# A change to a kernel

A Trainium2 kernel in raw Bass. Each change is traced through the code before it is run; then its result is given, and at the end why.

## The inputs

The reference program's inputs, by name, type and shape:

~~~text
x: float32 [12500, 32]
src: int32 [412500]
dst: int32 [412500]
edge_type_86: int32 [412500]
L0_gnn_attn_w: float32 [64]
L1_gnn_weight: float32 [16, 32, 32]
L1_gnn_w_comp: float32 [86, 16]
L1_gnn_self_loop_weight: float32 [32, 32]
L1_gnn_A1_w: float32 [32, 32]
L1_gnn_A1_b: float32 [32]
L1_gnn_A2_w: float32 [32, 32]
L1_gnn_A2_b: float32 [32]
L1_gnn_rel_emb: float32 [86, 32]
~~~

## The kernel

This version passes the check below. Parts that the changes do not touch are left out, as marked.

~~~python
from contextlib import ExitStack
import concourse.bass as bass
from concourse import mybir
fp32 = mybir.dt.float32
bf16 = mybir.dt.bfloat16
fp16 = mybir.dt.float16
u32 = mybir.dt.uint32
ALU = mybir.AluOpType
ACT = mybir.ActivationFunctionType
AX = mybir.AxisListType
P = 128
N, D, E = 12500, 32, 412500
RELS, BASES = 86, 16
J = 98
NP = P * J
K = 62
GROUPS = 52
T = K * GROUPS
EP = P * T
EB = 512
NEB = EP // EB
SB = 14
SH = SB // 2
K1 = 24
# ... lines 25 to 30 stand in the diff
W0 = D + 2
R8 = 16
RP = -(-RELS // R8)
SLOTS = RP * R8
X1 = R8
M1 = X1 + 2 * D
W1 = M1 + R8 * D
STORED = (RP - 1) * W1 + M1 + (RELS - (RP - 1) * R8) * D
CN = 3 * D + SLOTS
CHUNKS = 7
TB = 3
JQ = J // CHUNKS
WC = RELS * D + CN
# ... lines 44 to 57 left out
assert 2 * (GROUPS - NB + 1) == J and PB == R8 and GROUPS1 % 2 == 0 and 0 < KT < K1
assert J == LOWS * (HIGHS - 1) + TALL and COLS0 % BATCH == 0 and 2 * BATCH <= PC - AHEAD0 + 1 and HIGHS <= R8
assert E <= EP and T * (P - 1) < E and N <= NP and EP % EB == 0 and J % SB == 0
class Order:
    def __init__(self, engine, sem):
        self.engine, self.sem, self.count = engine, sem, 0
    def done(self, ins):
        ins.then_inc(self.sem, 1)
        self.count += 1
        self.engine.wait_ge(self.sem, self.count)
def build(nc, x, src, dst, etype, attn_w, weight, w_comp, self_w, a1_w, a1_b, a2_w, a2_b, rel_emb, out):
    def dram(name, shape, dt=fp32):
        return nc.dram_tensor(name, shape, dt, kind="Internal").ap()
    src_d = dram("src_padded", (EP, 1), u32)
    row_d = dram("row_of_edge", (EP, 1), u32)
    rel_d = dram("relation_in_row", (EP, 1), u32)
    dst_d = dram("dst_float", (EP, 1))
    last_d = dram("last_dst_of_block", (NEB,))
    end_d = dram("end_of_partition", (1 + P,))
    feat0_d = dram("layer0_rows", (NP, F0))
    sdst_d = dram("dst_scores", (NP, 1))
    z0_d = dram("dst_score_at_starts", (EP, 1))
# ... lines 80 to 85 stand in the diff
        def sb(name, shape, dt=fp32):
            return ctx.enter_context(nc.sbuf_tensor(name, shape, dt))
        def sem(name):
            return ctx.enter_context(nc.semaphore(name))
# ... lines 90 to 92 left out
        agg = sb("aggregate_nodes", [P, J, W0])
        yhat = agg[:, :, :].rearrange("p j c -> p (j c)")[:, 0:J * D].rearrange("p (j c) -> p j c", c=D)
        shared = sb("weights_and_zeros", [P, WC + 3 * WC // 2 + K * D // 2])
        wall = shared[0:D + 1, 0:WC]
# ... lines 97 to 102 left out
        basis = shared[0:BASES, WC + WC // 2:WC + WC // 2 + D * D]
        comp_t = sb("w_comp_t", [BASES, RELS])
        rel_t = sb("rel_emb_t", [D, RELS])
        a1b = sb("a1_and_bias", [D, D + 1])
        wattn = sb("attention_weights", [P, 2 * D])
        ident = sb("identity", [P, P])
        nid_u = sb("node_id_u", [P, J], u32)
        nid = sb("node_id", [P, J])
        kcnt = sb("block_of_node", [P, J])
        kblk = sb("block_index", [P, J], u32)
# ... lines 113 to 118 left out
        scat = sb("start_index", [P, J], u32)
        last = sb("last_edge_index", [P, J], u32)
        idx = sb("edge_row_index", [P, NB, K], u32)
        one = sb("chunk_scalars", [P, 16])
        first_u = sb("first_dst_index", [P, 1], u32)
        cedge_u = sb("first_segment_end_index", [P, 1], u32)
        cbase_u = sb("chunk_base_u", [P, 1], u32)
        prev, cnt, full, thr, cbase, cedge, y0init, mnew, mcar, e1, e2, cneg = (one[:, i:i + 1] for i in range(12))
        ylast = sb("last_y_hat", [P, D])
        code_u = sb("code_u", [P, PC], u32)
        high_u = sb("high_u", [P, PC], u32)
        code = sb("code", [P, 2, PC], fp16)
        identh = sb("identity_h", [P, P], fp16)
        lowid_u = sb("low_id_u", [P, LOWS], u32)
# ... lines 133 to 138 stand in the diff
        cfix = sb("carry_fixed", [P, 2 * D])
        cnb = sb("carry_back", [P, 2, D + 1])
        LOW = 25800
# ... lines 142 to 144 left out
        def view(at, shape, dt=None):
# ... lines 146 to 159 left out
        def take(shape, dt=None):
            v = view(place_at[0], shape, dt)
            n = 1
            for size in shape:
                n *= size
            place_at[0] += n
            return v
        srci, eti, dsti, dstf = (view(i * T, [T], dt) for i, dt in enumerate((u32, u32, u32, None)))
# ... lines 168 to 171 left out
        par = view(4 * T + NEB, [T], u32)
        sq0 = sdst_e[:, 0:J * D].rearrange("p (j c) -> p j c", c=D)
        rowi = eti
# ... lines 175 to 178 left out
        feat0 = agg[:, :, :].rearrange("p j c -> p (j c)")[:, 0:J * F0].rearrange("p (j c) -> p j c", c=F0)
        r0 = take([K, W0])
        r0t = take([D + 1, K + 1])
        x0x = take([D + 1, K + 1])
        e0 = take([K])
        el0 = take([K])
        neg0 = take([K])
        tm0 = take([K])
        d0 = take([2 * K])
        m0 = take([2, K + 1])
        ct = take([3 * P])
        cy = take([P])
        cn = take([P])
        cd = take([2 * P])
        cf = take([P])
        onehot = [take([LOWS, BATCH * P // 2], bf16) for _ in range(2)]
        tparts = [take([LOWS, TW // 2], bf16) for _ in range(2)]
# ... lines 196 to 201 left out
        high0 = [spare0[:, i * PC * HIGHS:(i + 1) * PC * HIGHS].rearrange("p (k a) -> p k a", a=HIGHS) for i in range(2)]
        tab = agg[:, :, :].rearrange("p j c -> p (j c)")[:, 0:J * F0].rearrange("p (j c) -> p j c", c=F0)
        tb = view(0, [TB, RP, W1])
# ... lines 205 to 210 stand in the diff
        g1 = take([2, K1, W1])
        z1, r1, r1t, contx, r1t_tail, contx_tail = (
            shared[:, at:at + n].rearrange("p (a b) -> p a b", b=b) for at, n, b in (
                (0, K1 * D, D), (K1 * D, 2 * K1 * D, 2 * D), (3 * K1 * D, D * (K1 + 1), K1 + 1),
                (4 * K1 * D + D, D * (K1 + 1), K1 + 1), (5 * K1 * D + 2 * D, D * (KT + 1), KT + 1),
                (5 * K1 * D + KT * D + 3 * D, D * (KT + 1), KT + 1)))
        lg = take([K1])
        av = take([K1])
        spare = h[:, :, :].rearrange("p j c -> p (j c)")
        pr = spare[:, 0:K1 * (D + R8)].rearrange("p (k c) -> p k c", c=D + R8)
# ... lines 221 to 226 stand in the diff
        by_column = ps[:, 0:7, :].rearrange("p b c -> p (b c)")
        hrow = by_column[:, 0:T].bitcast(u32)
        z0p = by_column[:, 0:T]
# ... lines 230 to 232 left out
        codes = ps[:, 4, 0:BATCH * P // 2].bitcast(fp16)
        neg0p, slope0 = (ps[:, 5, i * K:(i + 1) * K] for i in range(2))
        sum0 = ps[:, 5, 2 * K:3 * K + 1]
        x0b = sum0[:, 1:]
        found = [ps[:, 6 + i, 0:HIGHS * FP] for i in range(2)]
        zp = ps[:, 0:2, :].rearrange("p b c -> p (b c)")[:, 0:D * (K1 + 1)].rearrange("p (c k) -> p c k", k=K1 + 1)
        msp = zp
        zp_tail = ps[:, 0:2, :].rearrange("p b c -> p (b c)")[:, 0:D * (KT + 1)].rearrange(
            "p (c k) -> p c k", k=KT + 1)
        relp = [ps[:, 4 + i, 0:K1] for i in range(2)]
        which = ps[:, 6, 0:K1 * R8].rearrange("p (k a) -> p k a", a=R8)
# ... lines 244 to 249 stand in the diff
        s_w = sem("s_w")
        s_pool_init = sem("s_pool_init")
        s_set = sem("s_set")
# ... lines 253 to 315 left out
        s_agg0 = [sem(f"s_agg0_{i}") for i in range(-(-(J - TB - 1) // (2 * TB)) + 1)]
        s_h1 = sem("s_h1")
# ... lines 318 to 323 left out
        s_pbank = sem("s_pbank")
        s_ev_act = sem("s_ev_act")
        s_ev_dve = sem("s_ev_dve")
# ... lines 327 to 332 stand in the diff
        s_g1 = [sem(f"s_g1_{i}") for i in range(2)]
        s_g1_free = sem("s_g1_free")
        s_z1 = sem("s_z1")
# ... lines 336 to 346 left out
        s_agg1 = [sem(f"s_agg1_{i}") for i in range(J // JQ)]
        s_out = sem("s_out")
        s_out_d = sem("s_out_d")
        STEP = 2 * TB
        ready = [0] + list(range(TB + 1, J - 1, STEP)) + [J]
        PARTS = len(ready) - 1
# ... lines 353 to 359 stand in the diff
        whole = P - 1
        cuts = [(0, 112), (112, 124), (124, 127)]
        e_rest, n_rest = E - whole * T, N - whole * J
# ... lines 363 to 370 left out
        def spread(ap, shape):
            return ap.unsqueeze(len(ap.shape)).to_broadcast(shape)
        block = ctx.enter_context(nc.Block())
        @block.sync
        def _(sp):
# ... lines 376 to 383 left out
            def load_edges(tile, ap, landed):
                ap = ap.bitcast(u32)
# ... lines 386 to 389 left out
            load_edges(srci, src, s_src_in)
# ... lines 391 to 393 left out
            load_edges(eti, etype, s_in)
            sp.wait_ge(s_src_in, 4 * 16)
            src_c = src_d.rearrange("(p t) c -> p (t c)", t=T)
            sp.dma_start(src_c, srci).then_inc(s_src_d, 16)
# ... lines 398 to 413 left out
            sp.dma_start(basis.rearrange("b (i o) -> b i o", o=D), weight).then_inc(s_w, 16)
# ... lines 415 to 420 left out
            sp.dma_start(wall[0:D, RELS * D + D:RELS * D + 2 * D], self_w).then_inc(s_w, 16)
            for i, (w, bias) in enumerate(((a1_w, a1_b), (a2_w, a2_b))):
# ... lines 423 to 425 left out
                sp.dma_start(wall[D:D + 1, at:at + D], bias.rearrange("(a b) -> a b", a=1)).then_inc(s_w, 16)
# ... lines 427 to 432 left out
            sp.dma_start(rel_d.rearrange("(p t) c -> p (t c)", t=T), par).then_inc(s_index_d, 16)
# ... lines 434 to 445 left out
            for i, part in enumerate((high, middle, low)):
                sp.dma_start(wbias[i:i + 1, :], part[D:D + 1, RELS * D:WC]).then_inc(s_wplaced, 16)
# ... lines 448 to 454 left out
            def store0(b, g, turn):
# ... lines 456 to 461 left out
                sp.dma_start(z1_h[:, bass.ds(g * 2, 2), :], zeros[:, :].unsqueeze(1).to_broadcast([P, 2, K * D // 2])) \
                    .then_inc(s_zero1_d, 16)
            t_j = table_d.rearrange("(p j r) c -> p j (r c)", j=J, r=RP)
            def clear_unused(g):
                sp.dma_start(t_j[:, bass.ds(g * 2, 2), STORED:RP * W1],
                             zeros[:, 0:RP * W1 - STORED].unsqueeze(1).to_broadcast([P, 2, RP * W1 - STORED])) \
                    .then_inc(s_zero1_d, 16)
            for it in range(0, QUADS - 1):
                for b in range(NB):
                    store0(b, NB * it + b, it + 1)
                    clear_unused(NB * it + b)
            for b in range(NB):
                store0(b, GROUPS - NB + b, QUADS)
                if b == 0:
                    clear_unused(GROUPS - NB)
# ... lines 477 to 483 stand in the diff
                             tb[:, b, :, :].rearrange("p r c -> p (r c)")[:, 0:STORED]).then_inc(s_tb[b], 16)
            store_table(0, 0)
            for it in range(0, (J - 1) // TB):
                for u in range(TB):
                    store_table((u + 1) % TB, TB * it + u + 1)
                    sp.wait_ge(s_tb[u], 16 * (it + 1))
                    sp.sem_inc(s_tb_free, 1)
            store_table((J - 1) % TB, J - 1)
            sp.dma_start(yhat_d.rearrange("(p j) c -> p j c", j=J), yhat).then_inc(s_yhat_d, 16)
# ... lines 493 to 499 stand in the diff
            def load1(at, k=K1):
                sp.dma_start(z1[:, 0:k, :], z1_c[:, bass.ds(at, k), :]).then_inc(s_z1, 16)
            def load_rel(b, at, k=K1):
# ... lines 503 to 508 left out
            load1(0)
            for b in range(2):
                load_rel(b, b * K1)
            for it in range(0, PAIRS1 - 1):
# ... lines 513 to 526 stand in the diff
            sp.wait_ge(s_zp, GROUPS1)
            load1(GROUPS1 * K1, KT)
            store1(1, GROUPS1 - 1, PAIRS1)
            store1(0, GROUPS1, PAIRS1 + 1, KT)
            stores = 0
            for q in range(J // JQ):
                sp.wait_ge(s_out, q + 1)
                at = slice(q * JQ, (q + 1) * JQ)
# ... lines 535 to 537 left out
                n = min(n_rest - q * JQ, JQ)
                if n > 0:
                    at = slice(q * JQ, q * JQ + n)
                    sp.dma_start(out[whole * J:N, :].rearrange("(p j) c -> p j c", p=1)[:, at, :],
                                 xt[whole:P, at, :]).then_inc(s_out_d, 16)
                    stores += 1
            sp.wait_ge(s_out_d, stores * 16)
            sp.wait_ge(s_zero1_d, ZEROED)
            sp.wait_ge(s_feat0_d, 16)
# ... lines 547 to 552 stand in the diff
                pool.indirect_dma_start(tile, None, table, bass.IndirectOffsetOnAxis(ap=index, axis=0)) \
                    .then_inc(done, 16)
            pool.iota(nid_u[:, :], [[1, J]], base=0, channel_multiplier=J).then_inc(s_pool_init, 1)
            pool.iota(cbase_u[:, :], [[0, 1]], base=0, channel_multiplier=T).then_inc(s_pool_init, 1)
            pool.iota(rel_u[:, :], [[1, R8]], base=0, channel_multiplier=0).then_inc(s_pool_init, 1)
            pool.iota(lowid_u[:, :], [[P, LOWS]], base=0, channel_multiplier=1).then_inc(s_pool_init, 1)
            pool.memset(ident[:, :], 0.0).then_inc(s_pool_init, 1)
            pool.wait_ge(s_pool_init, 5)
            pool.affine_select(out=ident[:, :], in_=ident[:, :], compare_op=ALU.not_equal, fill=1.0,
                               base=0, pattern=[[-1, P]], channel_multiplier=1).then_inc(s_pool_init, 1)
            pool.wait_ge(s_feat0_d, 16)
            def first0(b, lo=0, hi=K):
                pool.wait_ge(s_idx_first, 1)
                for k in range(lo, hi):
                    gather(g0[b][:, k, :], feat0_d, idx[:, b, k:k + 1], s_g0[b])
# ... lines 568 to 575 left out
            for j in range(J):
                if j % SH == 0 and j >= SB:
                    pool.wait_ge(s_blk_used, j // SH - 1)
                gather(blocks[:, j % SB, :], dst_b, kblk[:, j:j + 1], s_blk[j // SH % 2])
# ... lines 580 to 589 left out
            gather(y0init, sdst_d, first_u[:, 0:1], s_y0init)
# ... lines 591 to 593 left out
            for it in range(1, QUADS):
                for b in range(NB):
                    pool.wait_ge(s_idx0[b], 16 * it)
                    pool.wait_ge(s_g0_free, NB * it + b - 1)
                    pool.nop(nofuse=True)
                    for k in range(KP):
                        gather(g0[b][:, k, :], feat0_d, idx[:, b, k:k + 1], s_g0[b])
            def fix(rows, width, all_stored, groups, turn):
                pool.wait_ge(all_stored, groups + 1)
                gather(crow[:, 0:width], rows, cedge_u[:, 0:1], s_crow)
# ... lines 604 to 608 left out
            for j in range(AHEAD):
                gather(agg[:, j, :], r0_d, last[:, j:j + 1], s_agg0[part_of[j]])
            pool.wait_ge(s_zero1_d, ZEROED)
            for j in range(J):
                for i in range(j + AHEAD, min(j + AHEAD + 1, J)):
                    gather(agg[:, i, :], r0_d, last[:, i:i + 1], s_agg0[part_of[i]])
                pool.wait_ge(s_ev_act, 6 * j + 12)
# ... lines 616 to 626 stand in the diff
                    gather(ylast[:, :], yhat_d, first_u[:, 0:1], s_yinit)
            for it in range(1, PAIRS1):
                for b in range(2):
# ... lines 630 to 636 stand in the diff
            for k in range(KT):
                gather(g1[:, 0, k, :], table_d, idx[:, 0, k:k + 1], s_g1[0])
            fix(r1_d, 2 * D, s_r1_free, GROUPS1 + 1, 2)
            for j in range(J):
                gather(sums1[:, j, :], r1_d, last[:, j:j + 1], s_agg1[j // JQ])
        @block.scalar
        def _(act):
# ... lines 644 to 650 left out
            act.activation(dstf, dsti, ACT.Copy).then_inc(s_dstf, 1)
            act.wait_ge(s_pool_init, 6)
            act.activation(identb[:, :], ident[:, :], ACT.Copy).then_inc(s_identb, 1)
            act.wait_ge(s_wps, 1)
            per = 5
            for q in range(0, D, per):
                n = min(per, D - q)
                act.activation(wall[0:D, 0:RELS * D].rearrange("i (r o) -> i o r", o=D)[:, q:q + n, :],
                               ps[0:D, q // per, 0:n * RELS].rearrange("i (o r) -> i o r", r=RELS),
                               ACT.Copy).then_inc(s_wrel, 1)
            act.activation(wall[:, RELS * D + 3 * D:RELS * D + 3 * D + RELS], ps[0:D + 1, 6, 2 * RELS:3 * RELS], ACT.Copy).then_inc(s_wrel, 1)
            act.wait_ge(s_wrel, 8)
            act.wait_ge(s_w, 160)
            act.activation(rest, wall[:, :], ACT.Copy).then_inc(s_wrel, 1)
            act.wait_ge(s_wparts, 1)
            act.wait_ge(s_z0, 16)
            act.activation(z0p, z0, ACT.Copy).then_inc(s_z0p, 1)
            def soft0(g, u):
# ... lines 669 to 671 left out
                act.activation(x0x[:, :, 1:K + 1], d0[:, 0:K].unsqueeze(1).to_broadcast([P, D + 1, K]), ACT.Exp) \
                    .then_inc(s_x0, 1)
                act.wait_ge(s_r0_free, g + 1)
                act.activation(r0[:, :, D + 1], m0[:, b, 1:K + 1], ACT.Copy)
                act.wait_ge(s_scan0, g + 1)
                act.activation(r0[:, :, 0:D + 1], by_edge(r0t), ACT.Copy).then_inc(s_r0, 1)
            for it in range(0, QUADS - 1):
                for u in range(NB):
                    soft0(NB * it + u, u)
# ... lines 681 to 685 left out
            act.activation(one[:, 9:11], one[:, 9:11], ACT.Exp).then_inc(s_cex, 1)
            def root(c):
                at = slice(ready[c], ready[c + 1])
                act.wait_ge(s_sqrt_in, 1 + c)
                act.activation(rstd[:, at], small[:, at], ACT.Sqrt).then_inc(s_sqrt, 1)
            root(0)
            act.sem_inc(s_ev_act, 6)
            def take_transposed(b):
                act.activation(hT[:, b, :], ps[:, 7, 0:2 * P], ACT.Copy).then_inc(s_hT, 1)
            act.wait_ge(s_tp, 1)
            take_transposed(0)
            def slot(n, b):
                act.wait_ge(s_tp, n + 2)
                act.wait_ge(s_pnode, n + 1)
                take_transposed((b + 1) % TB)
                act.wait_ge(s_tb_free, n + 1)
                for q in (0, 2, 4):
                    act.wait_ge(s_pbank, 6 * n + q + 1)
                    act.activation(tb[:, b, q, M1:W1], ps[:, q, :], ACT.Copy).then_inc(s_ev_act, 1)
                act.wait_ge(s_pnode, n + 2)
                act.activation(tb[:, b, :, X1:M1], ps[:, 6, 0:2 * D].unsqueeze(1).to_broadcast([P, RP, 2 * D]),
                               ACT.Copy).then_inc(s_ev_act, 1)
                act.activation(tb[:, b, :, 0:X1], ps[:, 6, 3 * D:CN].rearrange("p (r a) -> p r a", a=R8),
                               ACT.Copy).then_inc(s_ev_act, 1)
# ... lines 710 to 719 stand in the diff
                        slot(cols[c] + TB * it + u, u)
                for u in range(count % TB):
                    slot(cols[c] + count // TB * TB + u, u)
            def relation(b, turn, k=K1):
                act.wait_ge(s_rel[b], 16 * turn)
                act.activation(relp[b][:, 0:k], rel[:, b, 0:k], ACT.Copy)
            def y_starts(g, k=K1, same=contx, y=zp):
                act.activation(same[:, :, 1:], cont[:, bass.ds(g * K1, k)].unsqueeze(1).to_broadcast([P, D, k]),
                               ACT.Copy)
# ... lines 729 to 748 stand in the diff
            edges1(GROUPS1 - 2, 0, PAIRS1)
            edges1(GROUPS1 - 1, 1, PAIRS1 + 1, k_next=KT, same=contx_tail, y=zp_tail)
            edges1(GROUPS1, 0, None, KT, r1t_tail)
        @block.tensor
        def _(pe):
# ... lines 754 to 756 left out
            for q in range(D):
                nc.tensor.matmul(ps[0:D, q // 5, q % 5 * RELS:(q % 5 + 1) * RELS], bas[:, :, q], comp_t[:, :],
                                 start=True, stop=True)
            nc.tensor.matmul(ps[0:D + 1, 6, 2 * RELS:3 * RELS], a1b[:, :], rel_t[:, :], start=True, stop=True) \
                .then_inc(s_wps, 1)
            pe.wait_ge(s_pool_init, 6)
            def spell(n):
                pe.wait_ge(s_code, (n * BATCH + BATCH - 1) // PC + 1)
                for c in range(BATCH):
                    g, i = divmod(n * BATCH + c, PC)
                    ins = nc.tensor.transpose(codes[:, c * P:(c + 1) * P],
                                              code[:, g % 2, i:i + 1].to_broadcast([P, P]), identh[:, :])
# ... lines 769 to 797 left out
            pe.wait_ge(s_h1, 1)
            pe.wait_ge(s_identb, 1)
            pe.wait_ge(s_wplaced, 9 * 16)
            def transpose_slot(n):
                parts = hsp[:, bass.ds(n, 1), :].rearrange("p a c -> p (a c)")
                for i in range(2):
                    ins = nc.tensor.matmul(ps[:, 7, i * P:(i + 1) * P], parts[:, i * P:(i + 1) * P], identb[:, :],
# ... lines 805 to 808 left out
            def slot(n, b):
# ... lines 810 to 812 left out
                for q in range(6):
# ... lines 814 to 817 left out
                    wide = min(PB, RELS - q * PB) * D
                    at = slice(q * 512, q * 512 + wide)
                    nc.tensor.matmul(ps[:, q, 0:wide], hT[:, b, 0:P], wa[:, at], start=True, stop=False)
                    nc.tensor.matmul(ps[:, q, 0:wide], hT[:, b, P:2 * P], wb[:, at], start=False, stop=True) \
                        .then_inc(s_pbank, 1)
                pe.wait_ge(s_ev_act, 6 * n + 6)
                at = slice(RELS * D, WC)
                nc.tensor.matmul(ps[:, 6, 0:CN], hT[:, b, 0:P], wa[:, at], start=True, stop=False)
                nc.tensor.matmul(ps[:, 6, 0:CN], hT[:, b, P:2 * P], wb[:, at], start=False, stop=False)
                nc.tensor.matmul(ps[:, 6, 0:CN], ones3[:, :], wbias[:, :], start=False, stop=True) \
                    .then_inc(s_pnode, 1)
            for c in range(PARTS):
                pe.wait_ge(s_h1, c + 1)
                count = cols[c + 1] - cols[c]
                for it in range(0, count // TB):
                    for u in range(TB):
# ... lines 834 to 839 stand in the diff
            ins.then_inc(s_ct, 1)
            pe.wait_ge(s_cback, 2)
            nc.tensor.transpose(ps[:, 1, 0:D], cn1[0:D, :], ident[0:D, 0:D]).then_inc(s_cb, 1)
        @block.vector
        def _(v):
# ... lines 845 to 848 left out
            v.memset(srci[:, pad:T], 0)
            v.memset(eti[:, pad:T], 0)
            v.memset(prev, -1.0)
            v.memset(dsti[:, pad:T], NP - 1).then_inc(s_set, 1)
            v.memset(zeros[:, :], 0.0)
            v.memset(ones3[:, :], 1.0)
            v.memset(wall[:, RELS * D + 3 * D + RELS:WC], 0.0)
            v.memset(wall[D:D + 1, RELS * D + D:RELS * D + 2 * D], 0.0)
            v.memset(wall[D:D + 1, 0:RELS * D], 0.0).then_inc(s_set, 1)
# ... lines 858 to 860 left out
            v.tensor_copy(lowid[:, :], lowid_u[:, :])
            done(v.tensor_copy(cbase, cbase_u[:, :]))
            roots = [0]
            def layer_norm(at, count, xc, sq, to):
                sm, wide = small[:, at], [P, count, D]
                done(v.tensor_reduce(sm, xt[:, at, :], AX.X, ALU.add))
                done(v.tensor_scalar(sm, sm, -1.0 / D, None, ALU.mult))
                done(v.tensor_tensor(xc, xt[:, at, :], spread(sm, wide), ALU.add))
                done(v.tensor_tensor(sq, xc, xc, ALU.mult))
                done(v.tensor_reduce(sm, sq, AX.X, ALU.add))
                v.tensor_scalar(sm, sm, 1.0 / D, EPS, ALU.mult, ALU.add).then_inc(s_sqrt_in, 1)
# ... lines 872 to 874 left out
                return v.scalar_tensor_tensor(out=to, in0=xc, scalar=0.0, in1=spread(sm, wide), op0=ALU.max,
                                              op1=ALU.mult)
            v.wait_ge(s_x, 5 * 16)
            h0 = feat0[:, :, H0:H0 + D]
            for at in halves:
                done(v.tensor_reduce(small[:, at], xt[:, at, :], AX.X, ALU.add))
                done(v.tensor_scalar(small[:, at], small[:, at], -1.0 / D, None, ALU.mult))
                v.tensor_tensor(h0[:, at, :], xt[:, at, :], spread(small[:, at], [P, J // 2, D]), ALU.add) \
                    .then_inc(s_centered, 1)
            for i, at in enumerate(halves):
                v.wait_ge(s_sq, i + 1)
                done(v.tensor_reduce(small[:, at], sq0[:, at, :], AX.X, ALU.add))
                v.tensor_scalar(small[:, at], small[:, at], 1.0 / D, EPS, ALU.mult, ALU.add).then_inc(s_var, 1)
            for i, at in enumerate(halves):
                v.wait_ge(s_std, i + 1)
                done(v.reciprocal(small[:, at], rstd[:, at]))
                done(v.scalar_tensor_tensor(out=h0[:, at, :], in0=h0[:, at, :], scalar=0.0,
# ... lines 892 to 897 stand in the diff
            weighted(0)
            v.tensor_reduce(feat0[:, :, S0], sq0, AX.X, ALU.add).then_inc(s_feat0, 1)
            v.wait_ge(s_feat0, 1)
            weighted(1)
            v.tensor_reduce(small[:, :], sq0, AX.X, ALU.add).then_inc(s_sdst, 1)
            v.wait_ge(s_sdst, 1)
            v.wait_ge(s_in, 8 * 16)
# ... lines 905 to 910 stand in the diff
            done(v.tensor_copy(nidp, nid[:, :]))
            v.wait_ge(s_samples, 16)
            for j in range(J):
# ... lines 914 to 919 left out
            v.tensor_tensor(cont[:, 1:T], dstf[:, 1:T], dstf[:, 0:T - 1], ALU.is_equal)
            done(v.tensor_scalar(junk, dstf, dstf[:, 0:1], None, ALU.is_equal, ALU.add, accum_out=cnt))
            v.wait_ge(s_prev, 16)
            done(v.tensor_tensor(cont[:, 0:1], dstf[:, 0:1], prev, ALU.is_equal))
            v.tensor_scalar(full, cnt, float(T), None, ALU.is_equal)
            done(v.tensor_tensor(cedge, cbase, cnt, ALU.add))
            v.tensor_tensor(thr, full, cont[:, 0:1], ALU.mult)
            done(v.tensor_scalar(cedge_u[:, :], cedge, -1.0, None, ALU.add))
            for q in range(J // SH):
                v.wait_ge(s_blk[q % 2], 16 * SH * (q // 2 + 1))
                at, half = slice(q * SH, (q + 1) * SH), q % 2 * SH
# ... lines 931 to 933 left out
                done(v.tensor_reduce(ccnt[:, at], le, AX.X, ALU.add))
            v.scalar_tensor_tensor(out=end[:, :], in0=kcnt[:, :], scalar=float(EB), in1=ccnt[:, :], op0=ALU.mult,
                                   op1=ALU.add).then_inc(s_end, 1)
            v.wait_ge(s_end, 1)
            def starts(at):
                done(v.tensor_tensor(nonempty[:, at], start[:, at], end[:, at], ALU.is_lt))
                done(v.tensor_scalar(kcnt[:, at], nonempty[:, at], -FAR, FAR, ALU.mult, ALU.add))
                v.tensor_tensor(scat[:, at], start[:, at], kcnt[:, at], ALU.add).then_inc(s_nodeidx, 1)
            done(v.tensor_copy(start[:, 1:J], end[:, 0:J - 1]))
            starts(slice(1, J))
            v.wait_ge(s_start, 16)
            done(v.tensor_scalar(last[:, :], end[:, :], -1.0, 0.0, ALU.add, ALU.max))
# ... lines 946 to 951 stand in the diff
            done(v.tensor_tensor(rest, rest, wb[0:D + 1, :], ALU.subtract))
            v.tensor_copy(wlow[:, :], rest).then_inc(s_wparts, 1)
            v.wait_ge(s_wparts, 1)
# ... lines 955 to 957 left out
            v.tensor_tensor_scan(sdst_e[:, 0:T], cont[:, :], z0p, y0init, ALU.mult, ALU.add).then_inc(s_sde, 1)
# ... lines 959 to 965 left out
            def scores0(g):
                u, b, at = g % NB, g % 2, bass.ds(g * K, K)
                done(v.tensor_scalar(neg0p, cont[:, at], BIG, -BIG, ALU.mult, ALU.add))
# ... lines 969 to 973 left out
                done(v.tensor_scalar(slope0, e0, SLOPE, None, ALU.mult))
# ... lines 975 to 980 left out
            def weigh0(g):
                v.wait_ge(s_x0, g + 1)
                v.tensor_tensor(by_edge(b0t), g0[g % NB][:, :, H0:H0 + D], spread(x0b, [P, K, D]), ALU.mult) \
# ... lines 984 to 1006 left out
            def pick(g, i):
# ... lines 1008 to 1010 left out
                v.tensor_tensor(picked[col % 2].rearrange("p c a -> p a c"), found[col % 2].rearrange("p (a c) -> p a c", c=FP),
                                spread(high0[g % 2][:, i, :], wide), ALU.mult).then_inc(s_picked, 1)
# ... lines 1013 to 1030 left out
            v.tensor_copy(identh[:, :], ident[:, :]).then_inc(s_parts0, 1)
# ... lines 1032 to 1055 left out
            v.tensor_scalar(cin[:, 2, :], thr.to_broadcast([P, F]), BIG, -BIG, ALU.mult, ALU.add).then_inc(s_cin, 1)
# ... lines 1057 to 1079 left out
            done(v.tensor_scalar(crow[:, 0:F], crow[:, 0:F], e1, None, ALU.mult))
            v.tensor_copy(cfix[:, F:F + 1], mnew)
            v.scalar_tensor_tensor(out=cfix[:, 0:F], in0=cnb[:, 0, :], scalar=e2, in1=crow[:, 0:F], op0=ALU.mult,
# ... lines 1083 to 1085 left out
            def finish(q):
                at, count = slice(ready[q], ready[q + 1]), ready[q + 1] - ready[q]
                wide = [P, count, D]
                xc, sq = centered[:, 0:count, :], squares[:, 0:count, :]
                v.wait_ge(s_agg0[q], 16 * count)
                done(v.reciprocal(small[:, at], agg[:, at, D]))
                done(v.tensor_tensor(small[:, at], small[:, at], nonempty[:, at], ALU.mult))
                done(v.tensor_tensor(sq, agg[:, at, 0:D], spread(small[:, at], wide), ALU.mult))
                done(v.tensor_tensor(xt[:, at, :], xt[:, at, :], sq, ALU.add))
                done(layer_norm(at, count, xc, sq, h[:, at, :]))
                blocks8 = hsp[:, at, :].rearrange("p j (a c) -> p j a c", c=D)
                def place(first, copies, part):
                    return v.tensor_copy(blocks8[:, :, first:first + copies, :],
                                         part.unsqueeze(2).to_broadcast([P, count, copies, D]))
                done(place(0, 3, h[:, at, :]))
                done(v.tensor_tensor(xc, h[:, at, :], blocks8[:, :, 0, :], ALU.subtract))
                done(place(3, 3, xc))
                done(v.tensor_tensor(sq, xc, blocks8[:, :, 3, :], ALU.subtract))
                place(6, 2, sq).then_inc(s_h1, 1)
                v.wait_ge(s_h1, q + 1)
            finish(0)
            v.memset(one[:, 13:14], 0.0).then_inc(s_tb_free, TB)
            v.memset(one[:, 14:15], 0.0).then_inc(s_ev_dve, 3)
            def slot(n, b):
                v.wait_ge(s_tb_free, n + 1)
                for q in (1, 3, 5):
                    wide = min(PB, RELS - q * PB) * D
# ... lines 1113 to 1135 stand in the diff
                v.wait_ge(s_z1_used, g + 1)
                v.tensor_copy(ylast[:, :], y[:, :, k])
                v.tensor_tensor(which[:, 0:k, :], spread(relp[b][:, 0:k], [P, k, R8]),
                                slots[:, :].unsqueeze(1).to_broadcast([P, k, R8]), ALU.is_equal)
# ... lines 1140 to 1145 stand in the diff
                done(v.tensor_tensor(part[:, :, 0:D], rows[:, :, X1:X1 + D], by_edge(y), ALU.mult))
                v.tensor_reduce(lg[:, 0:k], part, AX.X, ALU.add).then_inc(s_lg, 1)
                v.tensor_copy(y[:, :, 0], r1t[:, :, K1])
                for i in range(4):
                    half = (R8 >> (i + 1)) * D
                    v.nop(nofuse=True)
                    done(v.copy_predicated(rows[:, :, M1:M1 + half], spread(bits[i][:, 0:k], [P, k, half]),
                                           rows[:, :, M1 + half:M1 + 2 * half]))
                v.wait_ge(s_th, g + 1)
                done(v.tensor_scalar(avp[:, 0:k], th[:, 0:k], 0.0, None, ALU.max))
                v.wait_ge(s_self, g + 1)
                v.tensor_tensor(by_edge(y), rows[:, :, M1:M1 + D], spread(avp[:, 0:k], [P, k, D]), ALU.mult) \
                    .then_inc(s_g1_free, 1)
# ... lines 1159 to 1169 stand in the diff
            v.wait_ge(s_ct, 2)
            done(v.tensor_copy(ct1[0:D, :], ps[0:D, 0, 0:2 * P]))
            v.tensor_tensor_scan(cn1[0:D, 1:P], ct1[0:D, P:P + C], ct1[0:D, 0:C], 0.0, ALU.mult, ALU.add) \
                .then_inc(s_cback, 1)
            v.wait_ge(s_cb, 2)
            done(v.tensor_copy(cnb[:, 0, 0:D], ps[:, 1, 0:D]))
            v.wait_ge(s_crow, 32)
            v.tensor_copy(cfix[:, D:2 * D], crow[:, D:2 * D])
            v.scalar_tensor_tensor(out=cfix[:, 0:D], in0=cnb[:, 0, 0:D], scalar=cont[:, 0:1], in1=crow[:, 0:D],
                                   op0=ALU.mult, op1=ALU.add).then_inc(s_cfix, 1)
            for q in range(J // JQ):
                at = slice(q * JQ, (q + 1) * JQ)
                v.wait_ge(s_agg1[q], 16 * JQ)
                total = sums1[:, at, 0:D]
                done(v.tensor_tensor(total, total, sums1[:, at, D:2 * D], ALU.add))
                done(v.tensor_tensor(total, total, spread(nonempty[:, at], [P, JQ, D]), ALU.mult))
# ... lines 1186 to 1203 left out
~~~

## The check

Each version is built for the chip and then run in the instruction-level simulator with its race detector on. The run must end, and the outputs must be finite and agree with the reference within bounds. A version can fail by a data race, a semaphore race, a deadlock, NaN or inf, wrong values, a read of memory that it has not written, or a refusal by the build. The simulator fills memory that was never written with NaN and refuses most reads of bytes that still belong to an earlier tile.

## Change 1, to the kernel above

~~~diff
--- before.py
+++ after.py
@@ -25,6 +25,7 @@
 GROUPS1 = T // K1
 PAIRS1 = GROUPS1 // 2
 KT = T - GROUPS1 * K1
+KG = K1 - 1
 NB = 4
 QUADS = GROUPS // NB
 F0 = D + 1
@@ -80,6 +81,8 @@
     r0_d = dram("layer0_scans", (EP, W0))
     table_d = dram("layer1_rows", (NP * RP, W1))
     yhat_d = dram("y_hat", (NP, D))
+    h1_d = dram("h1_rows", (NP, D))
+    xb_d = dram("h1_of_built_edges", (P * GROUPS1, D))
     z1_d = dram("y_hat_at_starts", (EP, D))
     r1_d = dram("layer1_scans", (EP, 2 * D))
     with ExitStack() as ctx:
@@ -133,6 +136,9 @@
         lowid = sb("low_id", [P, LOWS])
         rel_u = sb("slot_u", [P, R8], u32)
         slots = sb("slot", [P, R8])
+        src_b = sb("src_of_built_edges", [P, GROUPS1], u32)
+        code_b = sb("relation_of_built_edges", [P, GROUPS1], fp16)
+        wn = sb("node_weights", [D + 1, 2 * D])
         rel = sb("relation_of_edge", [P, 2, K1], u32)
         crow = sb("carry_row", [P, 2 * D])
         cin = sb("carry_in", [P, 3, D + 1])
@@ -205,6 +211,7 @@
         place_at[0] = TB * RP * W1
         hsp = take([J + 1, P], bf16)
         hT = take([TB, P], bf16)
+        x1s = take([GROUPS1, D])
         centered = zeros[:, 0:JQ * D].rearrange("p (j c) -> p j c", c=D)
         squares = zeros[:, JQ * D:2 * JQ * D].rearrange("p (j c) -> p j c", c=D)
         place_at[0] = 0
@@ -221,6 +228,16 @@
         ct1 = spare[:, K1 * (D + R8):K1 * (D + R8) + 2 * P]
         cn1 = spare[:, K1 * (D + R8) + 2 * P:K1 * (D + R8) + 3 * P]
         sums1 = view(0, [J, 2 * D])
+        built = agg[:, :, :].rearrange("p j c -> p (j c)")
+        wbas = built[0:D, 0:BASES * D]
+        wrel = built[0:RELS, BASES * D:BASES * D + BASES + D]
+        at_x = BASES * D + BASES + D
+        xT = built[0:D + 1, at_x:at_x + P]
+        which_r = built[0:RELS, at_x + P:at_x + 2 * P]
+        by_base = built[:, at_x + 2 * P:at_x + 2 * P + BASES * D].rearrange("p (o b) -> p o b", b=BASES)
+        at_x += 2 * P + BASES * D
+        by_rel = built[:, at_x:at_x + D]
+        xb = built[:, at_x + D:at_x + 3 * D].rearrange("p (a c) -> p a c", c=D)
         ps = ctx.enter_context(nc.psum_tensor("ps", [P, 8, 512], fp32))
         counted = ps[:, 6:8, :].rearrange("p b c -> p (b c)")[:, 0:NEB]
         nidp = ps[:, 7, 512 - J:512]
@@ -244,6 +261,13 @@
         bits = [ps[:, 6, K1 * R8 + i * K1:K1 * R8 + (i + 1) * K1].bitcast(u32) for i in range(4)]
         avp = ps[:, 7, K1:2 * K1]
         th = ps[:, 7, 0:K1]
+        based = ps[:, 2, 0:BASES * D]
+        codes_r = ps[0:RELS, 2, 0:P // 2].bitcast(fp16)
+        codes_rp = ps[:, 2, 0:P // 2].bitcast(fp16)
+        xTp = ps[0:D, 3, 0:P]
+        noded = ps[:, 3, P:P + 2 * D]
+        comp_e = ps[:, 3, P + 2 * D:P + 2 * D + BASES]
+        rel_e = ps[:, 3, P + 2 * D + BASES:P + 3 * D + BASES]
         s_in = sem("s_in")
         s_src_in = sem("s_src_in")
         s_x = sem("s_x")
@@ -327,6 +351,17 @@
         s_tb = [sem(f"s_tb{i}") for i in range(TB)]
         s_tb_free = sem("s_tb_free")
         s_yhat_d = sem("s_yhat_d")
+        s_h1_d = sem("s_h1_d")
+        s_x1 = sem("s_x1")
+        s_xb_d = sem("s_xb_d")
+        s_xb = [sem(f"s_xb{i}") for i in range(2)]
+        s_we = sem("s_we")
+        s_bt = sem("s_bt")
+        s_xT = sem("s_xT")
+        s_which_r = sem("s_which_r")
+        s_based = sem("s_based")
+        s_fill = sem("s_fill")
+        s_built = sem("s_built")
         s_z1_d = sem("s_z1_d")
         s_yinit = sem("s_yinit")
         s_idx1 = [sem(f"s_idx1_{i}") for i in range(2)]
@@ -353,7 +388,10 @@
         part_of = [q for q in range(PARTS) for _ in range(ready[q], ready[q + 1])]
         cols = [0] + [r - 1 for r in ready[1:-1]] + [J]
         assert all(c % TB == 0 for c in cols[:-1]) and max(b - a for a, b in zip(ready, ready[1:])) <= JQ
-        AHEAD = 2 * JQ
+        AHEAD = J
+        upto = [min(2 * c, PARTS - 1) for c in range(PARTS)]
+        whole_h1 = next(c for c in range(PARTS) if upto[c] == PARTS - 1) + 1
+        EACH = -(-GROUPS1 // (J - cols[whole_h1]))
         ZEROED = 16 * (GROUPS + J // 2)
         INDEX, START = 10, 10
         halves = [slice(0, J // 2), slice(J // 2, J)]
@@ -477,7 +515,14 @@
             for b in range(2):
                 sp.wait_ge(s_g0[b], 16 * (K + KP * (QUADS - 1)))
                 sp.dma_start(idx[:, b, 0:K1], row_c[:, b * K1:(b + 1) * K1]).then_inc(s_idx1[b], 16)
+            def store_h1(c):
+                first = 0 if c == 1 else ready[upto[c - 2] + 1]
+                sp.wait_ge(s_h1, upto[c - 1] + 1)
+                at = slice(first, ready[upto[c - 1] + 1])
+                sp.dma_start(h1_d.rearrange("(p j) c -> p j c", j=J)[:, at, :], h[:, at, :]).then_inc(s_h1_d, 16)
             def store_table(b, n):
+                if n in cols[1:whole_h1 + 1]:
+                    store_h1(cols.index(n))
                 sp.wait_ge(s_ev_act, 6 * n + 12)
                 sp.wait_ge(s_ev_dve, 3 * n + 6)
                 sp.dma_start(t_j[:, bass.ds(n, 1), 0:STORED].rearrange("p a c -> p (a c)"),
@@ -493,7 +538,19 @@
             for b in range(TB):
                 sp.wait_ge(s_tb[b], 16 * len(range(b, J, TB)))
             sp.sem_inc(s_tb_free, 1)
+            sp.wait_ge(s_x1, 16 * GROUPS1)
+            xb_c = xb_d.rearrange("(p g) c -> p g c", g=GROUPS1)
+            sp.dma_start(xb_c, x1s).then_inc(s_xb_d, 16)
             sp.wait_ge(s_z1_d, 16 * J)
+            sp.wait_ge(s_yhat_d, 16)
+            sp.dma_start(wbas.rearrange("i (b o) -> i b o", o=D), weight.rearrange("b i o -> i b o")).then_inc(s_we, 16)
+            sp.dma_start(wrel[:, 0:BASES], w_comp).then_inc(s_we, 16)
+            sp.dma_start(wrel[:, BASES:BASES + D], rel_emb).then_inc(s_we, 16)
+            sp.wait_ge(s_xb_d, 16)
+            def load_x(g):
+                sp.dma_start(xb[:, g % 2, :], xb_c[:, g, :]).then_inc(s_xb[g % 2], 16)
+            load_x(0)
+            load_x(1)
             z1_c = z1_d.rearrange("(p t) c -> p t c", t=T)
             rel_c = rel_d.rearrange("(p t) c -> p (t c)", t=T)
             r1_c = r1_d.rearrange("(p t) c -> p t c", t=T)
@@ -513,14 +570,16 @@
                 for b in range(2):
                     sp.wait_ge(s_zp, 2 * it + b + 1)
                     load1((2 * it + b + 1) * K1)
-                    sp.wait_ge(s_g1[b], 16 * K1 * (it + 1))
+                    sp.wait_ge(s_g1[b], 16 * KG * (it + 1))
                     sp.dma_start(idx[:, b, 0:K1], row_c[:, bass.ds((2 * it + b + 2) * K1, K1)]) \
                         .then_inc(s_idx1[b], 16)
                     store1(b, 2 * it + b, it + 1)
                     load_rel(b, (2 * it + b + 2) * K1)
+                    sp.wait_ge(s_bt, 2 * it + b + 1)
+                    load_x(2 * it + b + 2)
             sp.wait_ge(s_zp, GROUPS1 - 1)
             load1((GROUPS1 - 1) * K1)
-            sp.wait_ge(s_g1[0], 16 * K1 * PAIRS1)
+            sp.wait_ge(s_g1[0], 16 * KG * PAIRS1)
             sp.dma_start(idx[:, 0, 0:KT], row_c[:, GROUPS1 * K1:T]).then_inc(s_idx1[0], 16)
             store1(0, GROUPS1 - 2, PAIRS1)
             load_rel(0, GROUPS1 * K1, KT)
@@ -547,6 +606,7 @@
             sp.wait_ge(s_sdst_d, 16)
             sp.wait_ge(s_yhat_d, 16)
             sp.wait_ge(s_cfix_d, 32)
+            sp.wait_ge(s_h1_d, 16 * whole_h1)
         @block.gpsimd
         def _(pool):
             def gather(tile, table, index, done):
@@ -616,11 +676,17 @@
                 pool.indirect_dma_start(z1_d, bass.IndirectOffsetOnAxis(ap=scat[:, j:j + 1], axis=0),
                                         yhat[:, j, :], None, bounds_check=EP - 1, oob_is_err=False) \
                     .then_inc(s_z1_d, 16)
+                if j >= cols[whole_h1]:
+                    pool.wait_ge(s_h1_d, 16 * whole_h1)
+                    for g in range((j - cols[whole_h1]) * EACH, min((j - cols[whole_h1] + 1) * EACH, GROUPS1)):
+                        gather(x1s[:, g, :], h1_d, src_b[:, g:g + 1], s_x1)
             pool.wait_ge(s_tb_free, J + TB - 1)
             for b in range(2):
                 pool.wait_ge(s_idx1[b], 16)
                 pool.wait_ge(s_g1_free, b + 1)
-                for k in range(K1):
+                if b == 1:
+                    pool.wait_ge(s_xb_d, 16)
+                for k in range(KG):
                     gather(g1[:, b, k, :], table_d, idx[:, b, k:k + 1], s_g1[b])
                 if b == 0:
                     pool.wait_ge(s_yhat_d, 16)
@@ -630,7 +696,7 @@
                     pool.wait_ge(s_idx1[b], 16 * (it + 1))
                     pool.wait_ge(s_g1_free, 2 * it + b + 1)
                     pool.nop(nofuse=True)
-                    for k in range(K1):
+                    for k in range(KG):
                         gather(g1[:, b, k, :], table_d, idx[:, b, k:k + 1], s_g1[b])
             pool.wait_ge(s_idx1[0], 16 * (PAIRS1 + 1))
             pool.wait_ge(s_g1_free, GROUPS1 + 1)
@@ -710,10 +776,8 @@
                 act.activation(yhat[:, bass.ds(n, 1), :].rearrange("p a c -> p (a c)"), ps[:, 6, 2 * D:3 * D],
                                ACT.Copy).then_inc(s_ev_act, 1)
             for c in range(PARTS):
-                if c == 1:
-                    root(1)
-                if 1 <= c < PARTS - 1:
-                    root(c + 1)
+                for q in range(upto[c - 1] + 1, upto[c] + 1) if c > 0 else ():
+                    root(q)
                 count = cols[c + 1] - cols[c]
                 for it in range(0, count // TB):
                     for u in range(TB):
@@ -729,20 +793,34 @@
                 act.activation(y[:, :, 0], ylast[:, :], ACT.Copy)
                 act.wait_ge(s_z1, 16 * (g + 1))
                 act.activation(by_edge(y), z1[:, 0:k, :], ACT.Copy).then_inc(s_zp, 1)
+            def turn_x(g):
+                act.wait_ge(s_bt, g + 1)
+                act.activation(xT[0:D, :], xTp, ACT.Copy).then_inc(s_xT, 1)
+            def fill(g):
+                act.wait_ge(s_based, g + 1)
+                act.wait_ge(s_g1_free, g + 1)
+                act.activation(g1[:, g % 2, KG, X1:M1], noded, ACT.Copy).then_inc(s_fill, 1)
             def edges1(g, b, turn, k=K1, scanned=r1t, k_next=K1, same=contx, y=zp):
+                if g + 1 < GROUPS1:
+                    turn_x(g + 1)
                 act.wait_ge(s_lg, g + 1)
                 act.activation(th[:, 0:k], lg[:, 0:k], ACT.Tanh, scale=float(D) ** -0.5).then_inc(s_th, 1)
                 act.wait_ge(s_r1_free, g + 1)
                 act.activation(r1[:, 0:k, D:2 * D], g1[:, b, 0:k, X1 + D:M1], ACT.Copy).then_inc(s_self, 1)
                 if turn is not None:
                     relation(1 - b, turn, k_next)
+                if g + 1 < GROUPS1:
+                    fill(g + 1)
                 act.wait_ge(s_scan1, g + 1)
                 if turn is not None:
                     y_starts(g + 1, k_next, same, y)
                 act.activation(r1[:, 0:k, 0:D], by_edge(scanned), ACT.Copy).then_inc(s_r1, 1)
             act.wait_ge(s_yl, 1)
+            act.wait_ge(s_tb_free, J + TB - 1)
             relation(0, 1)
             y_starts(0)
+            turn_x(0)
+            fill(0)
             for it in range(0, PAIRS1 - 1):
                 edges1(2 * it, 0, it + 1)
                 edges1(2 * it + 1, 1, it + 2)
@@ -834,6 +912,21 @@
                         slot(cols[c] + TB * it + u, u)
                 for u in range(count % TB):
                     slot(cols[c] + count // TB * TB + u, u)
+            def base(g):
+                pe.wait_ge(s_xb[g % 2], 16 * (g // 2 + 1))
+                if g > 0:
+                    pe.wait_ge(s_built, g)
+                nc.tensor.transpose(xTp, xb[:, g % 2, :], ident[:, :])
+                nc.tensor.transpose(codes_rp, code_b[:, g:g + 1].to_broadcast([P, P]), identh[:, :]).then_inc(s_bt, 1)
+                pe.wait_ge(s_xT, g + 1)
+                pe.wait_ge(s_which_r, g + 1)
+                nc.tensor.matmul(based, xT[0:D, :], wbas.rearrange("i (b o) -> i o b", o=D), start=True, stop=True)
+                nc.tensor.matmul(noded, xT[:, :], wn[:, :], start=True, stop=True)
+                nc.tensor.matmul(ps[:, 3, P + 2 * D:P + 3 * D + BASES], which_r, wrel, start=True, stop=True) \
+                    .then_inc(s_based, 1)
+            pe.wait_ge(s_we, 48)
+            for g in range(GROUPS1):
+                base(g)
             pe.wait_ge(s_cin, 2)
             for i in range(2):
                 ins = nc.tensor.transpose(ps[0:D, 0, i * P:(i + 1) * P], cin[:, i, 0:D], ident[:, :])
@@ -892,6 +985,8 @@
                                             in1=spread(small[:, at], [P, J // 2, D]), op0=ALU.max, op1=ALU.mult))
             v.wait_ge(s_src_in, 4 * 16)
             v.tensor_copy(idx[:, :, :].rearrange("p b k -> p (b k)"), srci[:, 0:NB * K]).then_inc(s_idx_first, 1)
+            built_at = slice(KG, GROUPS1 * K1, K1)
+            v.tensor_copy(src_b[:, :], srci[:, built_at])
             def weighted(half):
                 w = wattn[:, half * D:(half + 1) * D].unsqueeze(1).to_broadcast([P, J, D])
                 done(v.tensor_tensor(sq0, h0, w, ALU.mult))
@@ -905,6 +1000,8 @@
             v.wait_ge(s_src_d, 16)
             done(v.tensor_scalar(hrow, eti, 4, None, ALU.logical_shift_right))
             done(v.scalar_tensor_tensor(out=par, in0=hrow, scalar=-float(R8), in1=eti, op0=ALU.mult, op1=ALU.add))
+            v.tensor_copy(code_b[:, :], eti[:, built_at])
+            done(v.memset(par[:, built_at], 0))
             v.scalar_tensor_tensor(out=rowi, in0=srci, scalar=float(RP), in1=hrow, op0=ALU.mult, op1=ALU.add) \
                 .then_inc(s_row, 1)
             v.wait_ge(s_row, 1)
@@ -946,6 +1043,7 @@
             starts(slice(0, 1))
             v.wait_ge(s_w, 160)
             v.wait_ge(s_wrel, 9)
+            v.tensor_copy(wn[:, :], wall[:, RELS * D:RELS * D + 2 * D])
             done(v.tensor_copy(wa[0:D + 1, :], rest))
             done(v.tensor_tensor(rest, rest, wa[0:D + 1, :], ALU.subtract))
             done(v.tensor_copy(wb[0:D + 1, :], rest))
@@ -1113,23 +1211,36 @@
                     v.wait_ge(s_pbank, 6 * n + q + 1)
                     v.tensor_copy(tb[:, b, q, M1:M1 + wide], ps[:, q, 0:wide]).then_inc(s_ev_dve, 1)
             for c in range(PARTS):
-                if c == 1:
-                    finish(1)
-                if 1 <= c < PARTS - 1:
-                    finish(c + 1)
+                for q in range(upto[c - 1] + 1, upto[c] + 1) if c > 0 else ():
+                    finish(q)
                 count = cols[c + 1] - cols[c]
                 for it in range(0, count // TB):
                     for u in range(TB):
                         slot(cols[c] + TB * it + u, u)
                 for u in range(count % TB):
                     slot(cols[c] + count // TB * TB + u, u)
-            v.memset(one[:, 15:16], 0.0).then_inc(s_g1_free, 2)
+            v.wait_ge(s_tb_free, J + TB - 1)
+            v.memset(g1[:, :, KG, 0:X1], 0.0)
+            v.wait_ge(s_z1_d, 16 * J)
+            v.wait_ge(s_yhat_d, 16)
+            v.memset(xT[D:D + 1, :], 1.0).then_inc(s_g1_free, 2)
             v.wait_ge(s_yinit, 16)
             v.memset(contx_tail[:, :, 0:1], 0.0)
             v.memset(contx[:, :, 0:1], 0.0).then_inc(s_yl, 1)
             v.memset(r1t[:, :, K1:K1 + 1], 0.0).then_inc(s_r1_free, 1)
             v.wait_ge(s_r1_free, 1)
             v.wait_ge(s_g1_free, 2)
+            def mark_relation(g):
+                v.wait_ge(s_bt, g + 1)
+                v.tensor_scalar(which_r, codes_r, lowid[0:RELS, 0:1], None, ALU.is_equal).then_inc(s_which_r, 1)
+            def build_row(g):
+                v.wait_ge(s_fill, g + 1)
+                v.tensor_tensor(by_base, based.rearrange("p (o b) -> p o b", b=BASES),
+                                comp_e.unsqueeze(1).to_broadcast([P, D, BASES]), ALU.mult)
+                done(v.tensor_tensor(by_rel, noded[:, 0:D], rel_e, ALU.mult))
+                v.tensor_reduce(g1[:, g % 2, KG, M1:M1 + D], by_base, AX.X, ALU.add)
+                v.tensor_reduce(g1[:, g % 2, KG, 0:1], by_rel, AX.X, ALU.add).then_inc(s_built, 1)
+                v.wait_ge(s_built, g + 1)
             def messages(g, b, landed, k=K1, y=zp, same=contx, scanned=r1t):
                 v.wait_ge(s_zp, g + 1)
                 v.tensor_tensor_scan(flat(y), flat(same), flat(y), 0.0, ALU.mult, ALU.add).then_inc(s_z1_used, 1)
@@ -1140,6 +1251,8 @@
                 for i in range(3):
                     v.tensor_scalar(bits[i][:, 0:k], rel[:, b, 0:k], R8 >> (i + 1), None, ALU.bitwise_and)
                 done(v.tensor_scalar(bits[3][:, 0:k], rel[:, b, 0:k], 1, None, ALU.bitwise_and))
+                if g + 1 < GROUPS1:
+                    mark_relation(g + 1)
                 v.wait_ge(s_g1[b], landed)
                 rows, part = g1[:, b, 0:k, :], pr[:, 0:k, :]
                 v.tensor_tensor(part[:, :, D:D + R8], rows[:, :, 0:X1], which[:, 0:k, :], ALU.mult)
@@ -1159,11 +1272,15 @@
                 v.wait_ge(s_g1_free, g + 3)
                 v.tensor_tensor_scan(flat(scanned), flat(same), flat(y), 0.0, ALU.mult, ALU.add).then_inc(s_scan1, 1)
                 v.wait_ge(s_scan1, g + 1)
+                if g + 1 < GROUPS1:
+                    build_row(g + 1)
                 v.wait_ge(s_r1, g + 1)
+            mark_relation(0)
+            build_row(0)
             for it in range(0, PAIRS1):
                 for b in range(2):
-                    messages(2 * it + b, b, 16 * K1 * (it + 1))
-            messages(GROUPS1, 0, 16 * (K1 * PAIRS1 + KT), KT, zp_tail, contx_tail, r1t_tail)
+                    messages(2 * it + b, b, 16 * KG * (it + 1))
+            messages(GROUPS1, 0, 16 * (KG * PAIRS1 + KT), KT, zp_tail, contx_tail, r1t_tail)
             v.tensor_copy(cin[:, 0, 0:D], r1t_tail[:, :, KT])
             v.tensor_copy(cin[:, 1, 0:D], thr.to_broadcast([P, D])).then_inc(s_cin, 1)
             v.memset(cn1[0:D, 0:1], 0.0)
~~~

### Trace

1. The hunks, in order.
- `KG = K1 - 1`: 23 gathered rows per layer-1 group, with the 24th built.
- DRAM `h1_d` and `xb_d`; SBUF `src_b`, `code_b` and `wn`.
- `x1s = take([GROUPS1, D])` after `hsp` and `hT`.
- Views of `agg`: `wbas`, `wrel`, `xT`, `which_r`, `by_base`, `by_rel`, `xb`.
- PSUM views in banks 2 and 3, and eleven semaphore names (`s_xb` a pair).
- `AHEAD = J`, `upto`, `whole_h1`, `EACH`.
- SP: `store_h1`, the store of `x1s`, weight loads, `load_x`, and s_g1 counts with KG.
- Pool: gathers into `x1s`, a wait on `s_xb_d` for b == 1, and KG gathers.
- ACT: new root order, `turn_x`, `fill`. PE: `base`.
- DVE: copies to `src_b`, `code_b` and `wn`, zeroed `par`, new finish order, memsets, `mark_relation`, `build_row`.

2. Constants. T = 62*52 = 3224, GROUPS1 = 134, PAIRS1 = 67, KT = 8. RP = 6, M1 = 80, W1 = 592. `ready` = 0, 4, 10, ..., 94, 98, so PARTS = 17. `cols` = 0, 3, 9, ..., 93, 98. `upto` = 0, 2, 4, ..., 16 at c = 8, so `whole_h1` = 9 and cols[9] = 51. EACH = ceil(134/47) = 3, which covers 141 places. The last x1s gathers are issued at j = 95 (g = 132, 133).

3. Finish order. At c = 1 DVE runs finish(1) and finish(2), and ACT runs root(1) and root(2). At c = 8 both run 15 and 16. The orders match. PE waits `s_h1` at c+1, which is never above upto[c]+1. Could a finish lack its gathers? Pool now issues all 98 before its `s_zero1_d` wait, with one semaphore per part. The later Pool range starts at j+98 and is empty. yhat slot n occupies words 32n to 32n+31 of agg, within rows up to n (34 words each), already consumed by a finish. This closes.

4. `store_h1`. c = 1 stores columns 0:4 after s_h1 1. c = 2 stores 4:16 after s_h1 3. c = 9 ends at ready[17] = 98 after s_h1 17. Nine DMAs give 144, and Pool waits for the full 144 at j = 51. SP reaches n = 51 after ev_act 318 and ev_dve 159. Its store_h1 is issued before those waits and DVE is already past finish(16), so there is no cycle.

5. Placement of `x1s`. The cursor starts at TB*RP*W1 = 3*6*592 = 10656 words. `hsp` adds 99*128 = 12672, giving 23328. `hT` adds 384, giving 23712. The size accounting is in words: `take` adds the product of the shape, while slot code uses `hT[:, b, P:2 * P]`, hence 256 bf16 in 128 words. `x1s` adds 134*32 = 4288, so it is words 23712 to 27999. The body of `view` is left out, but `g1 = take([2, K1, W1])` after `place_at[0] = 0` spans 0 to 28415 through the same function, so x1s adds no size beyond it.

6. Who touches the overlap? g1[:, 1] is words 14208 to 28415, so x1s lies wholly inside it. Pool protects its own gathers into b = 1 with `pool.wait_ge(s_xb_d, 16)`. Buffer 0 ends at 14207 and does not touch x1s. ACT's fill(1) waits `s_based` 2, which needs `s_xb[1]`, which follows SP's wait on `s_xb_d`; closed.

7. Is DVE protected in the same way? Its lines are `v.wait_ge(s_tb_free, J + TB - 1)` then `v.memset(g1[:, :, KG, 0:X1], 0.0)`. The second block of that memset starts at 14208 + 23*592 = 27824 and ends at 27839. In x1s that is offset 4112 to 4127, the upper half (columns 16 to 31) of row 128. So the memset writes live x1s bytes.

8. What orders it? s_tb_free has 3 from DVE, 96 from SP's loop and 1 from `sp.sem_inc(s_tb_free, 1)`, so 100 = J+TB-1 is met at that sem_inc. Only afterwards does SP execute `sp.wait_ge(s_x1, 16 * GROUPS1)` and issue `sp.dma_start(xb_c, x1s)`. The DMA reads the whole of x1s, row 128 included. DVE's waits on `s_z1_d` and `s_yhat_d` come after the memset. Neither names `s_xb_d` anyway. Nothing DVE waited on before is incremented after the x1s store, so the memset and the DMA read are unordered.

9. Is the gather of row 128 ordered with the memset? g = 128 is issued by Pool at j = 51+42 = 93, with completion on `s_x1`. DVE does not wait on s_x1. SP waits on it only after releasing DVE. A second unordered pair, write against write. The Trainium skill's DMA page gives the completion semaphore as the ordering available; earlier issue is not a substitute. If the memset falls between gather and store, half of node row 128 is stored as zero and group 128's built row is wrong. If it falls before the gather, the gather leaves nonzero data in the slot scores, where zeros are needed.

10. Counts of the rest. Per buffer, s_g1 reaches 16*23*67, then 16*8 more for the tail, matching messages and SP. load_x(g+2) waits s_bt g+1 and ends at 2*65+1+2 = 133. `xb`, `wbas` and `wrel` overwrite agg after SP has waited for s_z1_d 16*98 and s_yhat_d. xT row 32 is memset after the same two waits.

11. Banks 2 and 3. base(g) waits s_built g before rewriting them. The based matmul, in bank 2, waits s_which_r, the DVE reader of codes_r. The bank 3 matmuls wait s_xT, the ACT reader. ACT's fill waits s_based, and DVE's build_row waits s_fill. The Trainium skill's PSUM page says guarding by bank is enough, and each pair here is guarded. zp uses banks 0 and 1, relp 4 and 5. `wn`, [33, 64], is copied from wall after s_wrel 9 and s_w 160. The new matmul groups are each start and stop in one instruction, so a cleared bit in bank 3 harms no open accumulation.

12. Weighing. The new counts reach their targets and no cycle appears. The certain fault is the DVE memset of the second `g1` built-row header, words 27824 to 27839, against SP's DMA read of `x1s` and Pool's gather of row 128. It lacks order on every schedule, so the race detector should meet it before wrong values matter. The forecast is a data race in SBUF.

Verdict before the run: it fails with a data race (chance of passing: 5 in 100).

### Result

The version was refused by the build.

~~~text
AssertionError: tensor_tensor: in0 and in1 cannot both be in PSUM; an instruction reads at most one non-scalar input from PSUM (copy one to SBUF first)
  line 1318, in kernel: build(nc, *args)
  line 936, in build: @block.vector
  line 1279, in _: build_row(0)
  line 1238, in build_row: v.tensor_tensor(by_base, based.rearrange("p (o b) -> p o b", b=BASES),
~~~

## Trying a fix

The refusal names line 1238 of `build_row`, reached from line 1279. `based` is PSUM bank 2 and `comp_e` is PSUM bank 3, so the `by_base` product has two PSUM tensor inputs. The next product has the same slip: `noded` and `rel_e` both lie in bank 3. The change introduced both. One SBUF copy of the adjacent 16 + 32 columns cures both; it fits in `agg` after `xb`, at words 1424 to 1471 of 3332. DVE can make it after `s_fill`, before `s_built`. Steps 7 to 9 already hold a second fault: the header memset needs `s_xb_d`, so that wait is added. The memset is also widened to the whole built row, because `copy_predicated` names source columns beyond `M1 + D` that nothing fills in slot `KG`; whether older bytes cover them rests on left-out lines.

~~~diff
--- before.py
+++ after.py
@@ -239,4 +239,7 @@
         by_rel = built[:, at_x:at_x + D]
         xb = built[:, at_x + D:at_x + 3 * D].rearrange("p (a c) -> p a c", c=D)
+        edge_w = built[:, at_x + 3 * D:at_x + 4 * D + BASES]
+        comp_e = edge_w[:, 0:BASES]
+        rel_e = edge_w[:, BASES:BASES + D]
         ps = ctx.enter_context(nc.psum_tensor("ps", [P, 8, 512], fp32))
         counted = ps[:, 6:8, :].rearrange("p b c -> p (b c)")[:, 0:NEB]
@@ -267,6 +270,5 @@
         xTp = ps[0:D, 3, 0:P]
         noded = ps[:, 3, P:P + 2 * D]
-        comp_e = ps[:, 3, P + 2 * D:P + 2 * D + BASES]
-        rel_e = ps[:, 3, P + 2 * D + BASES:P + 3 * D + BASES]
+        edge_wp = ps[:, 3, P + 2 * D:P + 3 * D + BASES]
         s_in = sem("s_in")
         s_src_in = sem("s_src_in")
@@ -1221,5 +1223,6 @@
                     slot(cols[c] + count // TB * TB + u, u)
             v.wait_ge(s_tb_free, J + TB - 1)
-            v.memset(g1[:, :, KG, 0:X1], 0.0)
+            v.wait_ge(s_xb_d, 16)
+            v.memset(g1[:, :, KG, :], 0.0)
             v.wait_ge(s_z1_d, 16 * J)
             v.wait_ge(s_yhat_d, 16)
@@ -1236,4 +1239,5 @@
             def build_row(g):
                 v.wait_ge(s_fill, g + 1)
+                done(v.tensor_copy(edge_w, edge_wp))
                 v.tensor_tensor(by_base, based.rearrange("p (o b) -> p o b", b=BASES),
                                 comp_e.unsqueeze(1).to_broadcast([P, D, BASES]), ALU.mult)
~~~

Each product now reads one PSUM tensor, and `done` orders the copy before both. The copy's place in `agg` is free after the `s_z1_d` and `s_yhat_d` waits. The `s_xb_d` wait orders the memset after the gathers and the store of `x1s`; neither needs later DVE work, so no cycle appears. The wider memset ends before `s_g1_free` admits `fill`. The remaining risk is a fault in the long change that the refusal hid, perhaps in left-out lines. Chance of passing: 66 in 100.

The patched version passed the check.

The run confirms that the build accepts the patched version and that it passes the check; it was not run on a chip. The patch cures the refusal by moving one factor of each product to SBUF. It gives up an early DVE memset, which now waits for the store of `x1s`. The wait and the wider memset were not tested alone; the widening guesses at left-out lines. ACT's `fill`, after its `s_based` wait, could also hold the copy.

## Why change 1 failed

The deciding rule is one non-scalar PSUM input per instruction. The build's message states it, and the Trainium skill's PSUM page gives the same limit for VectorE. Neither `comp_e` nor `rel_e` is a [P, 1] scalar, and different banks do not help, since the rule counts inputs. Before the change, the printed layer-1 product `rows[:, :, 0:X1]` by `which` kept one factor in SBUF, and DVE's `slot` only copied from PSUM.

On a chip. The build refuses this version, so no program exists and nothing reaches a chip.

The trace in hindsight. Step 11 is where the refusal was missed. Its account of the waits holds, but it took `build_row` only as a reader ordered by `s_fill` and never set its two inputs side by side. The printed definitions of the PSUM views, set against the two `tensor_tensor` calls, show the refusal at once.

Step 12 ranked the race as met first; a refusal at build time comes before any race can be detected. Step 10 is loose as well: `16*8` more applies only to `s_g1[0]`, because the tail gathers use buffer 0. Step 4 misplaces two counts: 318 and 159 are the waits that `store_table` makes for n = 51 after its `store_h1`, while SP reaches n = 51 after the waits of n = 50, which are 312 and 156. DVE is past `finish(16)` at those counts too, so the step's conclusion stands.

In the second fault, steps 7 to 9, the addresses and the missing order recount correctly, but no run showed the race: the failing version was refused before simulation. The last sentence of step 9 is wrong about the values. `par` is zero at the built edges, so `which` is 1 only for slot 0 there; `build_row` writes column 0, and any finite value in columns 1 to 15 is multiplied by zero. A memset before the gather would therefore leave the score unchanged, while a memset between the gather and the store would still spoil the row of group 128. In the patched version `v.wait_ge(s_xb_d, 16)` stands before the memset and supplies the order that those steps found missing.

To carry over. When a change adds Vector instructions on matmul results, resolve both tensor inputs of each one to its memory before studying order: two non-scalar inputs from PSUM are refused, whatever banks they lie in.
